# Context mixing, channel mixing, cross-attention and a top-2 expert layer

A Trainium2 kernel in raw Bass, and a series of changes to it. Each change is traced through the code, then its result is given.

Each engine runs its own instruction stream, and counting semaphores alone order them. A loop over `STEPS` staggers eight images through three normalised sublayers: the tensor engine fills PSUM banks, the scalar and vector engines read them, and Pool computes inverse deviations and clears buffers. In the attention part `scores` writes raw scores to `ring[j]`, the vector engine's `maxima` reduces them into `mx16`, and `weigh`, `spread_out` and `project` follow the exponentials. Pool's `scatter` sends normalised token rows, each with a row number and a weight behind its 256 channels, to `slots_dram` sorted by expert. The last part works through the slot tiles in turns of three and sums the expert outputs.

## The inputs

The reference program's inputs, by name, type and shape:

~~~text
x: float32 [8, 256, 256]
ctx_1024: float32 [8, 77, 256]
g_xattn: float32 [2]
g_ffn: float32 [2]
L0_ffn_W_r: float32 [256, 256]
L0_ffn_W_k: float32 [256, 256]
L0_ffn_W_v: float32 [256, 256]
L0_ffn_mu_r: float32 [256]
L0_ffn_mu_k: float32 [256]
L1_xattn_w_q: float32 [256, 256]
L1_xattn_b_q: float32 [256]
L1_xattn_w_kv: float32 [256, 512]
L1_xattn_b_kv: float32 [512]
L1_xattn_w_out: float32 [256, 256]
L1_xattn_b_out: float32 [256]
L1_ffn_Wg: float32 [8, 256]
L1_ffn_W1: float32 [8, 1024, 256]
L1_ffn_b1: float32 [8, 1024]
L1_ffn_Wo: float32 [256, 512]
L1_ffn_bo: float32 [256]
~~~

## The kernel

This version passes the check below. Parts that the changes do not touch are left out, as marked.

~~~python
from contextlib import ExitStack
import numpy as np
import concourse.bass as bass
from concourse import mybir
from concourse.alu_op_type import AluOpType as ALU
F32 = mybir.dt.float32
F32R = mybir.dt.float32r
BF16 = mybir.dt.bfloat16
U32 = mybir.dt.uint32
I32 = mybir.dt.int32
ACT = mybir.ActivationFunctionType
AX_X = mybir.AxisListType.X
P = 128
B, T, D = 8, 256, 256
KT = D // P
TT = T // P
C = 77
H, HD = 16, 16
HB = P // HD
QR = 32
NQ = P // QR
E, TOPK = 8, 2
F = 512
FT = F // P
IT = B // 2
EPS = 1e-5
CAP = B * T + P
TILES = (B * T * TOPK + E * (P - 1)) // P
IDLE = TILES - B * T * TOPK // P
SLOTS = E * CAP + IDLE * P
ROW = D + 16
WAYS = 3
TURNS = TILES // WAYS
assert TILES == WAYS * TURNS
EARLY = 2
assert WAYS * EARLY * P <= B * T * TOPK * (IT - 1) // IT - E * (P - 1)
QT = 4
CXB = 4
STEPS = 3 * B + 4
RANKS = 64
SMALL = 14
CLEARED = 11
def start(eng, *sems, value):
    for s in sems:
        for one in s if isinstance(s, list) else [s]:
            eng.sem_inc(one, value)
def this(i, w):
    return WAYS * i + w + 1 + WAYS
def before(i, w):
    return WAYS * i + w + 1
def after(eng, sem, count):
    if count > 0:
        eng.wait_ge(sem, count)
def image(n):
    return 0 <= n < B
class Steps:
    def __init__(self, eng, sem, base):
        self.eng, self.sem, self.base, self.n = eng, sem, base, 0
    def done(self, instruction):
        self.n += 1
        instruction.then_inc(self.sem, 1)
    def wait(self):
        self.eng.wait_ge(self.sem, self.base + self.n)
def build(nc, d, out):
    with ExitStack() as ctx:
        def sb(name, shape, dt=F32):
            return ctx.enter_context(nc.sbuf_tensor(name, shape, dt))
        def sem(name):
            return ctx.enter_context(nc.semaphore(name))
        def pair(make, name, *a):
            return [make(f"{name}{u}", *a) for u in range(2)]
        def sems(name, count):
            return [sem(f"{name}{k}") for k in range(count)]
        w_r, w_k, w_v, w_q, w_out = (sb(n, [P, KT, D]) for n in ("w_r", "w_k", "w_v", "w_q", "w_out"))
        w_kv = sb("w_kv", [P, KT, 2 * D])
        w_g = sb("w_g", [P, KT, E])
        w_o = sb("w_o", [P, FT, D])
        w_1 = sb("w_1", [P, E, KT, 2 * F])
        b_1 = sb("b_1", [P, E, 2 * F])
        chan = sb("chan", [P, 4, KT])
        rows = sb("rows", [P, 3, D])
        gates = sb("gates", [P, 4])
        tg = sb("tg", [P, 4])
        half_tg = sb("half_tg", [P, 1])
        ident = sb("ident", [P, P])
        tri_ones16 = sb("tri_ones16", [P, 2, P], BF16)
        ident16 = sb("ident16", [P, P], BF16)
        headmask = sb("headmask", [P, 2])
        negsel16 = sb("negsel16", [P, 2 * KT, C], BF16)
        onesel = sb("onesel", [C, 2 * KT, QR])
        spread = sb("spread", [P, KT, P])
        iotas = sb("iotas", [P, 2, E])
        tile_no = sb("tile_no", [1, TILES + 1])
        zeros = sb("zeros", [P, ROW])
        numbers = sb("numbers", [P, 1 + WAYS])
        carrier = sb("carrier", [P, 15])
        table_in = sb("table_in", [P, 1])
        stats = pair(sb, "stats", [P, TT, 6])
        mv = pair(sb, "mv", [P, TT, 2])
        rstd = pair(sb, "rstd", [P, TT])
        shift = pair(sb, "shift", [P, TT])
        cx = [sb(f"cx{k}", [C, D]) for k in range(CXB)]
        cxT = sb("cxT", [P, B, KT, C])
        aT = pair(sb, "aT", [P, KT, T])
        aTs = pair(sb, "aTs", [P, KT, T + 1])
        kT = pair(sb, "kT", [P, KT, C])
        vbd = pair(sb, "vbd", [C, H, QR])
        xr = pair(sb, "xr", [P, KT, T])
        xk = pair(sb, "xk", [P, KT, T])
        qT16 = pair(sb, "qT16", [P, KT, T], BF16)
        mx16 = pair(sb, "mx16", [P, TT, P], BF16)
        mT = pair(sb, "mT", [P, T], BF16)
        lower = b_1[:, 0:E // 2, :].rearrange("p e f -> p (e f)")
        diff = [lower[:, u * KT * T:(u + 1) * KT * T].rearrange("p (k t) -> p k t", k=KT) for u in range(2)]
        ge = [lower[0:C, (2 * KT + u) * T:(2 * KT + u + 1) * T] for u in range(2)]
        gT = [lower[0:C, (2 * KT + 2 + u) * T:(2 * KT + 3 + u) * T] for u in range(2)]
        probs = b_1[0:C, E // 2:E, :].rearrange("p e f -> p (e f)").rearrange("p (c h t) -> p c h t", h=2, t=T)
        z3own = pair(sb, "z3own", [P, TT, ROW])
        stats3 = pair(sb, "stats3", [P, TT, 6])
        mv3 = pair(sb, "mv3", [P, TT, 2])
        rstd3 = pair(sb, "rstd3", [P, TT])
        shift3 = pair(sb, "shift3", [P, TT])
        half_power = sb("half_power", [P, TT])
        lg = sb("lg", [P, 2 * TT, E])
        top = sb("top", [P, 2 * TT, 8])
        topi = sb("topi", [P, 2 * TT, 8], U32)
        topf = sb("topf", [P, TOPK, 2 * TT])
        dl = sb("dl", [P, 2 * TT, E + 1])
        el = sb("el", [P, 2 * TT, E + 1])
        zsum = sb("zsum", [P, 2 * TT])
        second1 = sb("second1", [P, 2 * TT])
        gden = sb("gden", [P, 2 * TT])
        wsum = pair(sb, "wsum", [P, 2 * TT])
        meta = sb("meta", [P, IT, TOPK, 2 * TT, 2])
        oh = sb("oh", [P, TOPK, 2 * TT, E])
        chosen = sb("chosen", [P, 2 * TT, E], BF16)
        pos = sb("pos", [P, 2 * TT, E])
        ohpos = sb("ohpos", [P, TOPK, 2 * TT, E])
        slotf = sb("slotf", [P, TOPK * 2 * TT])
        slot = pair(sb, "slot", [P, TOPK * 2 * TT], U32)
        fills = pair(sb, "fill", [P, E])
        xres = sb("xres", [P, B, TT, D])
        filled = sb("filled", [P, E])
        filled_i = sb("filled_i", [P, E], I32)
        fill_i = sb("fill_i", [1, E], I32)
        ntiles = sb("ntiles", [P, E])
        ones_row = sb("ones_row", [P, E])
        cum = sb("cum", [P, E])
        used = sb("used", [P, E + 1])
        step = sb("step", [P, E])
        cxT_flat = cxT[0:1, :, :, :].rearrange("p n k c -> p (n k c)")
        past, pastn = (cxT_flat[:, a * TILES * E:(a + 1) * TILES * E].rearrange("p (t e) -> p t e", e=E) for a in range(2))
        tile_e = sb("tile_e", [1, TILES])
        tile_c = sb("tile_c", [1, TILES])
        tile_w = sb("tile_w", [1, TILES], I32)
        tile_r = sb("tile_r", [1, TILES], I32)
        numbers_u = sb("numbers_u", [P, WAYS], U32)
        weight = sb("weight", [P, WAYS])
        until_last_loop = ExitStack()
        def early_sb(name, shape, dt=F32):
            return until_last_loop.enter_context(nc.sbuf_tensor(name, shape, dt))
        kbd = early_sb("kbd", [P, B, KT, 2, C])
        kbd16 = early_sb("kbd16", [P, B, KT, 2, C], BF16)
        z = pair(early_sb, "z", [P, TT, D])
        th = pair(early_sb, "th", [P, TT, D])
        kaz = pair(early_sb, "kaz", [P, TT, ROW])
        def flat(a):
            return a.rearrange("p a b -> p (a b)")
        ka = [flat(kaz[u][:, :, :])[:, 0:KT * T].rearrange("p (k t) -> p k t", k=KT) for u in range(2)]
        z3 = [z3own[0], z3own[1], kaz[0], kaz[1]]
        qT, zc = xk, xr
        attT = [aTs[u][:, :, 1:T + 1] for u in range(2)]
# ... lines 173 to 191 left out
        bank = [ctx.enter_context(nc.psum_tensor(f"bank{i}", [P, 512], F32)) for i in range(8)]
# ... lines 193 to 197 left out
        slots_dram = nc.dram_tensor("slots_dram", (SLOTS, ROW), F32, kind="Internal").ap()
        hidden_dram = nc.dram_tensor("hidden_dram", (TOPK * B * T + WAYS * P, F), F32, kind="Internal").ap()
# ... lines 200 to 227 left out
        y_out_done = pair(sem, "y_out_done")
        s_init, s_clear = sem("s_init"), sem("s_clear")
        block = ctx.enter_context(nc.Block())
        def halves(a):
            return a[:, :].rearrange("p (k t) -> p k t", k=KT)
        def pad(eng, experts):
            eng.wait_ge(s_clear, CLEARED)
            eng.wait_ge(fill_ready, 1)
            for e in experts:
                at = eng.value_load(fill_i[0:1, e:e + 1], min_val=0, max_val=E * CAP - P)
                eng.dma_start(slots_dram[bass.ds(at, P), :], zeros[:, :]).then_inc(pad_done, 16)
        def quadrant(j):
            return slice(QR * j, QR * (j + 1))
        def mix_out(n):
            return (gen[0], dens)[n % 2]
        def rank_bank(p):
            return gen[1] if p < IT - 1 else dens
        def sent_by(eng, counts, p):
            for u in range(2):
                after(eng, counts[u], 16 * TT * p)
# ... lines 248 to 251 left out
            def load_x(n):
                sp.dma_start(xres[:, n, :, :], d["x"][n, :, :].rearrange("(t p) d -> p t d", p=P)).then_inc(x_in[n], 16)
            def load_context(n):
                sp.dma_start(cxT[:, n, :, :], d["ctxT"][n, :, :].rearrange("(k p) c -> p k c", p=P)).then_inc(cx_in[n], 16)
                sp.dma_start(cx[n % CXB][:, :], d["ctx"][n, :, :]).then_inc(cx_in[n], 16)
# ... lines 257 to 317 left out
                    load_hidden(i + 1, TT + t)
                store(i, 0)
                for t in range(TT):
                    load_hidden(i + 2, t)
                store(i, 1)
            for t in range(TT):
                load_hidden(IT - 1, TT + t)
            for i in range(IT - 2, IT):
                for u in range(2):
                    store(i, u)
            for u in range(2):
                sp.wait_ge(y_out_done[u], 1 + 16 * IT)
        @block.gpsimd
        def _(pool):
            start(pool, number_ready, g_free, value=WAYS)
            start(pool, sum_ready, value=QT)
            pool.memset(half_power[:, :], -0.5).then_inc(s_init, 1)
            for u in range(2):
                pool.memset(aTs[u][:, :, 0:1], 0.0).then_inc(s_init, 1)
            pool.memset(zeros[:, :], 0.0).then_inc(s_clear, 1)
            pool.wait_ge(s_init, 3)
            steps = Steps(pool, pool_step, 0)
            def inverse_deviation(q):
                u = q % 2
                after(pool, var_ready, q + 1)
                after(pool, z_ready, q - 1)
                steps.done(pool.tensor_scalar(shift[u][:, :], mv[u][:, :, 0], -1.0, None, ALU.mult))
                steps.done(pool.tensor_tensor(rstd[u][:, :], mv[u][:, :, 1], half_power[:, :], ALU.pow))
                steps.wait()
                pool.tensor_tensor(shift[u][:, :], shift[u][:, :], rstd[u][:, :], ALU.mult)\
                    .then_inc(rstd_ready, 1)
            def keys(n):
                after(pool, kT_ready, n + 1)
                if n == 0:
                    pool.wait_ge(s_mid, 64)
                for k in range(KT):
                    for dst in (kbd16, kbd):
                        ins = pool.tensor_tensor(dst[:, n, k, :, :],
                                                 kT[n % 2][:, k, :].unsqueeze(1).to_broadcast([P, 2, C]),
                                                 headmask[:, :].unsqueeze(2).to_broadcast([P, 2, C]), ALU.mult)
                ins.then_inc(kbd_ready, 1)
            def clear():
                for u in range(2):
                    pool.memset(vbd[u][:, :, :], 0.0).then_inc(s_clear, 1)
                    pool.memset(mx16[u][:, :, :], 0.0).then_inc(s_clear, 1)
                    pool.memset(z3own[u][:, :, D:ROW], 0.0).then_inc(s_clear, 1)
                    pool.memset(kaz[u][:, 1, D:ROW], 0.0).then_inc(s_clear, 1)
                pool.memset(ones_row[:, :], 1.0).then_inc(s_clear, 1)
            def idle_rows():
                pool.wait_ge(s_small, 16 * SMALL)
                pool.wait_ge(s_clear, CLEARED - 1)
                pool.tensor_copy(zeros[:, D:D + 1], numbers[:, 0:1]).then_inc(s_clear, 1)
                pool.wait_ge(s_clear, CLEARED)
                for i in range(IDLE):
                    pool.dma_start(slots_dram[E * CAP + i * P:E * CAP + (i + 1) * P, :],
                                   zeros[:, :]).then_inc(s_idle, 16)
            def output_shift(n):
                after(pool, x2_done, n + 1)
                after(pool, z_ready, 2 * B + n + 1)
                after(pool, s_const, 4)
                pool.tensor_tensor(xres[:, n, :, :], xres[:, n, :, :],
                                   rows[:, 1, :].unsqueeze(1).to_broadcast([P, TT, D]), ALU.add).then_inc(bout_done, 1)
            def inverse_deviation3(n):
                u = n % 2
                after(pool, var3_ready, n + 1)
                after(pool, z3_ready, n - 1)
                steps.done(pool.tensor_scalar(shift3[u][:, :], mv3[u][:, :, 0], -1.0, None, ALU.mult))
                steps.done(pool.tensor_tensor(rstd3[u][:, :], mv3[u][:, :, 1], half_power[:, :], ALU.pow))
                steps.wait()
                pool.tensor_tensor(shift3[u][:, :], shift3[u][:, :], rstd3[u][:, :], ALU.mult)\
                    .then_inc(rstd3_ready, 1)
            def scatter(p, k):
                counts = (sent_first, sent)[k]
                after(pool, slot_ready, p + 1)
                after(pool, weights_ready, p + 1)
                for u in range(2):
                    if k == 1:
                        after(pool, sent_first[u], 16 * TT * (p + 1))
                    rows_u = z3[(2 * p + u) % 4]
                    after(pool, z3_ready, 2 * p + u + 1)
                    pool.tensor_tensor(rows_u[:, :, D:D + 2], meta[:, p, k, TT * u:TT * (u + 1), :],
                                       zeros[:, 0:2 * TT].rearrange("p (t c) -> p t c", t=TT), ALU.add)\
                        .then_inc(meta_put[u], 1)
                for u in range(2):
                    rows_u = z3[(2 * p + u) % 4]
                    pool.wait_ge(meta_put[u], TOPK * p + k + 1)
                    pool.tensor_tensor(carrier[:, 3 + u:4 + u], zeros[:, 0:1], zeros[:, 0:1], ALU.add)
                    for t in range(TT):
                        c = k * 2 * TT + TT * u + t
                        pool.indirect_dma_start(
                            out=slots_dram, out_offset=bass.IndirectOffsetOnAxis(ap=slot[p % 2][:, c:c + 1], axis=0),
                            in_=rows_u[:, t, :], in_offset=None).then_inc(counts[u], 16)
            def note(i, w):
                pool.wait_ge(sl_in[w], 1 + 16 * (i + 1))
                pool.wait_ge(gh_ready, before(i, w))
                pool.tensor_tensor(weight[:, w:w + 1], sl[w][:, D + 1:D + 2], zeros[:, 0:1], ALU.add)
                pool.tensor_scalar(number[w], sl[w][:, D:D + 1], numbers[:, 1 + w:2 + w], None,
                                   ALU.min).then_inc(number_ready, 1)
# ... lines 416 to 447 left out
            def free(i, w):
                pool.wait_ge(g_sent[w], 16 * (i + 1))
                pool.tensor_tensor(carrier[:, 12 + w:13 + w], zeros[:, 0:1], zeros[:, 0:1], ALU.add)\
                    .then_inc(g_free, 1)
# ... lines 452 to 471 left out
        def _(act):
# ... lines 473 to 478 left out
            def table(function):
                act.activation(table_in[:, :], gates[:, 0:1], function)
# ... lines 481 to 502 left out
            def gelu(n):
                after(act, h_ps, n + 1)
                after(act, g_ready, n - 1)
                act.activation(ge[n % 2], ring[n % 2][0:C, 0:T], ACT.Gelu).then_inc(ge_ready, 1)
# ... lines 507 to 525 left out
            def queries(n, dst, ready):
# ... lines 527 to 534 left out
                ins.then_inc(ready, 1)
            def maxima(n):
                after(act, mT_ps, n + 1)
                after(act, st_ps, 8 * (n - 1))
                act.activation(mT[n % 2][:, :], nums[:, 0:T], ACT.Copy).then_inc(mT_ready, 1)
# ... lines 540 to 569 left out
            for s in range(STEPS):
# ... lines 571 to 612 left out
                if image(m + 1):
                    maxima(m + 1)
            def take_in(i, w):
                act.wait_ge(slT_ps, this(i, w))
# ... lines 617 to 653 left out
        def _(pe):
# ... lines 655 to 727 left out
            def context_values(n):
# ... lines 729 to 734 left out
                ins.then_inc(v_ps, 1)
            def scores(n, t):
                u = n % 2
                after(pe, q16_ready, n + 1)
                after(pe, kbd_ready, n + 1)
                if n == 0:
                    after(pe, th_ready, B)
                    after(pe, rk_ready, B)
                for k in range(KT):
                    for j in range(NQ):
                        if k == 0 and t == 0:
                            after(pe, exp_done, 8 * (n - 1) + NQ + j + 1)
                        if k == 0 and t == 1:
                            after(pe, max_done, 8 * n + j + 1)
                        ins = pe.matmul(ring[j][:, k * 2 * C:(k + 1) * 2 * C], qT16[u][quadrant(j), k, t * P:(t + 1) * P],
                                        kbd16[quadrant(j), n, k, :, :].rearrange("p m c -> p (m c)"), start=True, stop=True)
                        if k == KT - 1:
                            ins.then_inc(s_ps, 1)
            def maxima(n):
                after(pe, max_done, 8 * n + 8)
                after(pe, aT_ready, 2 * B + min(n + 2, B))
                after(pe, num_ready, n)
                for t in range(TT):
                    ins = pe.matmul(nums[:, t * P:(t + 1) * P], mx16[n % 2][:, t, :], ident16[:, :], start=True, stop=True)
                ins.then_inc(mT_ps, 1)
# ... lines 760 to 775 left out
            def weigh(n, k):
                u = n % 2
                after(pe, exp_done, 8 * n + NQ * (k + 1))
                if k == 0:
                    after(pe, yb_ready, B)
                    after(pe, v_ready, min(n + 2, B))
                    after(pe, lg_taken, n - 1)
                for m in range(2):
                    for j in range(NQ):
                        ins = pe.matmul(dens[quadrant(j), 0:T], onesel[:, 2 * k + m, :], probs[:, NQ * k + j, m, :],
                                        start=(k == 0 and m == 0), stop=(k == 1 and m == 1))
                if k == 1:
                    ins.then_inc(den_ps, 1)
                for m in range(2):
                    for j in range(NQ):
                        ins = pe.matmul(nums[quadrant(j), k * T:(k + 1) * T], vbd[u][:, HB * k + 2 * j + m, :],
                                        probs[:, NQ * k + j, m, :], start=(m == 0), stop=(m == 1))
                ins.then_inc(pv_done, 1)
            def spread_out(n):
                after(pe, rden_ready, n + 1)
                after(pe, x3_done, n)
                after(pe, yb_ready, B)
                for k in range(KT):
                    ins = pe.matmul(gen[0][:, k * T:(k + 1) * T], spread[:, k, :], rden, start=True, stop=True)
                ins.then_inc(spread_ps, 1)
            def project(n):
                after(pe, attT_ready, n + 1)
                by_token(halves(gen[0]), attT[n % 2], w_out).then_inc(out_ps, 1)
            def transpose3(n):
                after(pe, z3_ready, n + 1)
                after(pe, q16_ready, min(n + 3, B))
                after(pe, q_ready, min(n + 3, B))
                after(pe, rank_taken, n // 2)
                after(pe, aT3_ready, n)
                transposes(halves(gen[1]), z3[n % 4]).then_inc(z3T_ps, 1)
            def logits(n):
                after(pe, aT3_ready, n + 1)
                after(pe, rden_ready, min(n + 2, B))
                after(pe, lg_taken, n)
                for t in range(TT):
                    for kt in range(KT):
                        ins = pe.matmul(dens[:, t * E:(t + 1) * E], zc[n % 2][:, kt, t * P:(t + 1) * P], w_g[:, kt, :],
                                        start=(kt == 0), stop=(kt == KT - 1))
                ins.then_inc(lg_ps, 1)
            def ranks_of(p):
                after(pe, oh_ready, p + 1)
                after(pe, q_ready, min(2 * p + 5, B))
                after(pe, q16_ready, min(2 * p + 5, B))
                after(pe, aT3_ready, min(2 * p + 2, B))
                after(pe, lg_taken, min(2 * p + 2, B))
                for t in range(2 * TT + 1):
                    dst = rank_bank(p)[:, RANKS + t * E:RANKS + (t + 1) * E]
                    for a in range(t):
                        ins = pe.matmul(dst, tri_ones16[:, 1, :], chosen[:, a, :], start=(a == 0), stop=(a == 2 * TT - 1))
                    if t < 2 * TT:
                        ins = pe.matmul(dst, tri_ones16[:, 0, :], chosen[:, t, :], start=(t == 0), stop=True)
                ins.then_inc(rank_ps, 1)
            for s in range(STEPS):
                if image(s - 1):
                    transpose(s - 1)
                    context_keys(s - 1)
                    hidden_of(s - 1)
                if image(s - 2):
                    mixed_in(s - 2)
                r = s - B - 2
                if r == 0:
                    pe.wait_ge(s_mid, 64)
                if image(r):
                    key(r)
                    receptance(r)
                    value(r)
                if image(r + 2):
                    transpose(B + r + 2)
                m = s - 2 * B - 2
                if m == -2:
                    pe.wait_ge(s_small, 16 * SMALL)
                if image(m):
                    less_maxima(m, 0)
                if image(m - 1):
                    project(m - 1)
                if image(m):
                    less_maxima(m, 1)
                for p in range(IT - 1):
                    if m == 2 * p + 3:
                        ranks_of(p)
                if image(m):
                    weigh(m, 0)
                    weigh(m, 1)
                if image(m + 1):
                    scores(m + 1, 0)
                if image(m - 1):
                    transpose3(m - 1)
                if image(m):
                    spread_out(m)
                if image(m + 1):
                    scores(m + 1, 1)
                if image(m - 1):
                    logits(m - 1)
                if image(m + 2):
                    transpose(2 * B + m + 2)
                    context_values(m + 2)
                if image(m + 1):
                    maxima(m + 1)
                if image(m + 2):
                    queries(m + 2)
            pe.wait_ge(early_ready, 1)
            pe.wait_ge(s_w1, 16 * E)
            pe.wait_ge(x3_done, B)
            def take_in(i, w):
                pe.wait_ge(sl_in[w], 1 + 16 * (i + 1))
                pe.wait_ge(slT_ready, before(i, w))
                for kt in range(KT):
                    ins = pe.transpose(slT_bank[w][:, kt * P:(kt + 1) * P], sl[w][:, kt * P:(kt + 1) * P], ident[:, :])
                ins.then_inc(slT_ps, 1)
            def hidden(i, w, between):
                e = pe.value_load(tile_w[0:1, bass.ds(WAYS * i + w, 1)], min_val=0, max_val=E - 1)
                pe.wait_ge(slT_ready, this(i, w))
                pe.wait_ge(gh_ready, before(i, w))
                for m in (1, 0):
                    for kt in range(KT):
                        ins = pe.matmul(hid[w][m][:, :], slT[w][:, kt, :],
                                        w_1[:, bass.ds(e, 1), kt, m * F:(m + 1) * F].rearrange("p e f -> p (e f)"),
                                        start=(kt == 0), stop=(kt == KT - 1))
                    ins.then_inc(hh_ps, 1)
                    if m == 1:
                        between()
            def slot_turn(i, more):
                for w in range(WAYS):
                    hidden(i, w, lambda: take_in(i, w + 1) if w < WAYS - 1 else take_in(i + 1, 0) if more else None)
            take_in(0, 0)
            hidden(0, 0, lambda: take_in(0, 1))
            ranks_of(IT - 1)
            hidden(0, 1, lambda: take_in(0, 2))
            pe.wait_ge(rank_taken, IT)
            hidden(0, 2, lambda: take_in(1, 0))
            for i in range(1, EARLY):
                slot_turn(i, True)
            pe.wait_ge(tab_ready, 1)
            with pe.Fori(EARLY, TURNS - 1) as i:
                slot_turn(i, True)
            slot_turn(TURNS - 1, False)
            def transpose_sum(i, q):
# ... lines 918 to 948 left out
        def _(dve):
# ... lines 950 to 952 left out
            def residual(n):
                return flat(xres[:, n, :, :])
# ... lines 955 to 967 left out
                    dve.wait_ge(x_in[n], 16)
                elif stage == 1:
                    after(dve, x1_done, n + 1)
                else:
                    after(dve, x2_done, n + 1)
                after(dve, rstd_ready, q - 1)
                after(dve, z_ready, q - 1)
                statistics(xres[:, n, :, :], stats[q % 2], mv[q % 2], var_ready)
            def gate(n):
                u = n % 2
                after(dve, ge_ready, n + 1)
                after(dve, o_ps, n - 1)
                dve.tensor_tensor(gT[u], ge[u], ring[u][0:C, 0:T], ALU.mult).then_inc(g_ready, 1)
            def mixed_in(n):
                after(dve, o_ps, n + 1)
                after(dve, z_ready, n + 1)
                dve.scalar_tensor_tensor(residual(n), ring[2 + n % 2][:, :], tg[:, 0:1], residual(n),
                                         ALU.mult, ALU.add).then_inc(x1_done, 1)
            def shift_mix(n):
                u = n % 2
                after(dve, aT_ready, B + n + 1)
                after(dve, xr_ready, n - 1)
                cur, prev = aTs[u][:, :, 1:T + 1], aTs[u][:, :, 0:T]
                c.done(dve.tensor_tensor(diff[u], cur, prev, ALU.subtract))
                c.wait()
                for dst, m, ready, read in ((xk, 1, xk_ready, kk_ps), (xr, 0, xr_ready, r_ps)):
                    after(dve, read, n - 1)
                    for k in range(KT):
                        ins = dve.scalar_tensor_tensor(dst[u][:, k, :], diff[u][:, k, :], chan[:, m, k:k + 1],
                                                       prev[:, k, :], ALU.mult, ALU.add)
                    ins.then_inc(ready, 1)
            def received(n):
                u = n % 2
                after(dve, y_ps, n + 1)
                after(dve, th_ready, n + 1)
                dve.scalar_tensor_tensor(flat(th[u][:, :, :]), flat(th[u][:, :, :]), 1.0, mix_out(n)[:, :],
                                         ALU.add, ALU.mult).then_inc(yb_ready, 1)
                after(dve, yb_ready, n + 1)
                after(dve, z_ready, B + n + 1)
                dve.scalar_tensor_tensor(residual(n), flat(th[u][:, :, :]), half_tg[:, 0:1], residual(n),
                                         ALU.mult, ALU.add).then_inc(x2_done, 1)
            def values(n):
                u = n % 2
                after(dve, v_ps, n + 1)
                after(dve, pv_done, KT * (n - 1))
                if n == 0:
                    dve.wait_ge(s_clear, CLEARED - 1)
                from_ps, bias, to = (a.rearrange("p (j c) -> p j c", j=HB) for a in (
                    dens[0:C, D:2 * D], rows[0:C, 0, :], flat(vbd[u][:, :, :])))
                for m in range(2):
                    ins = dve.tensor_tensor(to[:, :, m * (QR + HD):m * (QR + HD) + HD], from_ps[:, :, m * HD:(m + 1) * HD],
                                            bias[:, :, m * HD:(m + 1) * HD], ALU.add)
                ins.then_inc(v_ready, 1)
            def maxima(n, t):
                after(dve, mT_ps, n - 1)
                for j in range(NQ):
                    after(dve, s_ps, 8 * n + NQ * t + j + 1)
                    dve.tensor_reduce(mx16[n % 2][:, t, QR * j:QR * j + 2 * KT],
                                      ring[j][:, 0:2 * KT * C].rearrange("p (h c) -> p h c", h=2 * KT),
                                      AX_X, ALU.max).then_inc(max_done, 1)
            def denominators(n):
                after(dve, den_ps, n + 1)
                after(dve, spread_ps, n)
                after(dve, x2_done, B)
                dve.reciprocal(rden, dens[:, 0:T]).then_inc(rden_ready, 1)
            def attended(n):
                after(dve, spread_ps, n + 1)
                after(dve, num_ready, n + 1)
                after(dve, out_ps, n - 1)
                dve.tensor_tensor(attT[n % 2], num, halves(gen[0]), ALU.mult).then_inc(attT_ready, 1)
            def added(n):
                after(dve, out_ps, n + 1)
                after(dve, bout_done, n + 1)
                dve.scalar_tensor_tensor(residual(n), gen[0][:, :], tg[:, 2:3], residual(n),
                                         ALU.mult, ALU.add).then_inc(x3_done, 1)
                after(dve, x3_done, n + 1)
                after(dve, rstd3_ready, n - 1)
                after(dve, z3_ready, n - 1)
                statistics(xres[:, n, :, :], stats3[n % 2], mv3[n % 2], var3_ready)
            def take_logits(n):
                after(dve, lg_ps, n + 1)
                after(dve, v_ps, min(n + 4, B))
                dve.tensor_copy(flat(lg[:, TT * (n % 2):TT * (n % 2 + 1), :]), dens[:, 0:TT * E]).then_inc(lg_taken, 1)
            def choose(p):
                after(dve, lg_taken, 2 * p + 2)
                dve.memset(carrier[:, 0:1], 0.0)
                for t in range(2 * TT):
                    c.done(dve.max(top[:, t, :], lg[:, t, :]))
                c.wait()
                after(dve, el_ready, p)
                dve.tensor_tensor(dl[:, :, 0:E], lg[:, :, :], top[:, :, 0:1].to_broadcast([P, 2 * TT, E]), ALU.subtract)
                dve.tensor_tensor(dl[:, :, E], top[:, :, 1], top[:, :, 0], ALU.subtract).then_inc(dl_ready, 1)
                for t in range(2 * TT):
# ... lines 1061 to 1071 left out
            def place(p):
                old, new = fills[p % 2], fills[(p + 1) % 2]
                after(dve, rank_ps, p + 1)
                c.done(dve.tensor_tensor(pos[:, :, :], rank_bank(p)[:, RANKS:RANKS + 2 * TT * E].rearrange(
                    "p (t e) -> p t e", e=E), old[:, :].unsqueeze(1).to_broadcast([P, 2 * TT, E]), ALU.add))
                c.done(dve.tensor_tensor(new[:, :], rank_bank(p)[:, RANKS + 2 * TT * E:RANKS + (2 * TT + 1) * E],
                                         old[:, :], ALU.add))
                c.wait()
                dve.tensor_tensor(carrier[:, 1:2], carrier[:, 0:1], carrier[:, 0:1], ALU.add).then_inc(rank_taken, 1)
                for k in range(TOPK):
                    c.done(dve.tensor_tensor(ohpos[:, k, :, :], oh[:, k, :, :], pos[:, :, :], ALU.mult))
                c.wait()
                c.done(dve.tensor_reduce(slotf[:, :], ohpos[:, :, :, :].rearrange("p k t e -> p (k t) e"), AX_X, ALU.add))
                c.wait()
                sent_by(dve, sent_first, p - 1)
                sent_by(dve, sent, p - 1)
                dve.tensor_copy(slot[p % 2][:, :], slotf[:, :]).then_inc(slot_ready, 1)
            def weights(p):
                after(dve, el_ready, p + 1)
                second = el[:, :, E]
                c.done(dve.tensor_reduce(zsum[:, :], el[:, :, 0:E], AX_X, ALU.add))
                c.done(dve.tensor_scalar(second1[:, :], second, 1.0, None, ALU.add))
                c.wait()
                c.done(dve.scalar_tensor_tensor(zsum[:, :], zsum[:, :], 1e-9, second1[:, :], ALU.mult, ALU.add))
                c.wait()
                c.done(dve.reciprocal(gden[:, :], zsum[:, :]))
                c.wait()
                dve.tensor_scalar(meta[:, p, 0, :, 1], gden[:, :], tg[:, 3:4], None, ALU.mult)
                dve.tensor_tensor(wsum[p % 2][:, :], second1[:, :], gden[:, :], ALU.mult)
                dve.scalar_tensor_tensor(meta[:, p, 1, :, 1], gden[:, :], tg[:, 3:4], second, ALU.mult, ALU.mult)\
                    .then_inc(weights_ready, 1)
# ... lines 1103 to 1145 left out
                c.done(dve.tensor_tensor(used[:, 0:E], ntiles[:, :], cum[:, :], ALU.subtract))
                c.wait()
                c.done(dve.tensor_scalar(used[:, 0:E], used[:, 0:E], float(WAYS * EARLY), 0.0, ALU.add, ALU.max))
                c.wait()
                c.done(dve.tensor_tensor(used[:, 0:E], used[:, 0:E], ntiles[:, :], ALU.min))
                c.wait()
                dve.tensor_copy(filled[:, :], ntiles[:, :]).then_inc(early_ready, 1)
            tab = Steps(dve, tab_step, 0)
            for s in range(STEPS):
                if image(s):
                    moments(s)
                if s == 0:
                    dve.wait_ge(s_first, 64)
                    dve.wait_ge(s_tg, 1)
                    dve.tensor_scalar(half_tg[:, :], tg[:, 1:2], 0.5, None, ALU.mult).then_inc(s_const, 1)
                if image(s - 2):
                    gate(s - 2)
                if image(s - 3):
                    mixed_in(s - 3)
                r = s - B - 2
                if image(r - 1):
                    received(r - 1)
                if image(r + 2):
                    moments(B + r + 2)
                if image(r + 1):
                    shift_mix(r + 1)
                if r == 3:
                    dve.wait_ge(s_small, 16 * SMALL)
                    dve.tensor_copy(fills[0][:, :], iotas[:, 1, :]).then_inc(s_const, 1)
                    dve.tensor_scalar(rows[:, 1, :], rows[:, 1, :], tg[:, 2:3], None, ALU.mult).then_inc(s_const, 1)
                    dve.tensor_scalar(rows[:, 2, :], rows[:, 2, :], tg[:, 3:4], None, ALU.mult).then_inc(s_const, 1)
                    dve.wait_ge(s_const, 4)
                m = s - 2 * B - 2
                if image(m + 1):
                    values(m + 1)
                if image(m + 2):
                    moments(2 * B + m + 2)
                for p in range(IT):
                    if m == 2 * p + 3:
                        choose(p)
                if image(m - 1):
                    added(m - 1)
                for p in range(IT):
                    if m == 2 * p + 3:
                        place(p)
                        weights(p)
                if image(m):
                    denominators(m)
                for t in range(TT):
                    if image(m + 1):
                        maxima(m + 1, t)
                if image(m):
                    attended(m)
                if image(m - 1):
                    take_logits(m - 1)
                for p in range(IT - 1):
                    if m == 2 * p + 4:
                        output_bias(p)
                if m == B - 1:
                    early_table(tab, fills[(IT - 1) % 2])
            fill = fills[IT % 2]
            dve.tensor_copy(fill_i[:, :], fill[0:1, :]).then_inc(fill_ready, 1)
            tiles_filled(tab, fill, P - 1)
            tab.done(dve.tensor_tensor(ntiles[:, :], ntiles[:, :], used[:, 0:E], ALU.subtract))
            tab.wait()
            tab.done(dve.tensor_tensor(step[:, :], ntiles[:, :], used[:, 0:E], ALU.add))
            tab.wait()
            tab.done(dve.tensor_tensor(step[:, :], step[:, :], used[:, 1:E + 1], ALU.subtract))
            tab.wait()
            table(tab, WAYS * EARLY, TILES - WAYS * EARLY)
            dve.tensor_copy(filled[:, :], ntiles[:, :]).then_inc(tab_ready, 1)
            output_bias(IT - 1)
            dve.wait_ge(s_b1, 32)
            dve.wait_ge(tab_ready, 1)
            with dve.Fori(0, TURNS) as i:
                for w in range(WAYS):
                    e = dve.value_load(tile_w[0:1, bass.ds(WAYS * i + w, 1)], min_val=0, max_val=E - 1)
                    bias = [b_1[:, bass.ds(e, 1), m * F:(m + 1) * F].rearrange("p e f -> p (e f)") for m in range(2)]
                    dve.wait_ge(hh_ps, 2 * WAYS * i + 2 * w + 1)
                    dve.wait_ge(sig_ready, before(i, w))
                    dve.tensor_tensor(gate_h[w], hid[w][1][:, :], bias[1], ALU.add).then_inc(gate_ready, 1)
                    dve.wait_ge(hh_ps, 2 * WAYS * i + 2 * w + 2)
                    dve.tensor_tensor(val_h[w], hid[w][0][:, :], bias[0], ALU.add).then_inc(val_ready, 1)
                    dve.wait_ge(val_ready, this(i, w))
                    dve.wait_ge(sig_ready, this(i, w))
                    dve.wait_ge(number_ready, this(i, w))
                    dve.wait_ge(g_free, before(i, w))
                    dve.scalar_tensor_tensor(g_h[w], val_h[w], weight[:, w:w + 1], sig_h[w], ALU.mult, ALU.mult)\
                        .then_inc(gh_ready, 1)
            dve.wait_ge(w_o_hi_ready, 1)
            dve.tensor_tensor(w_o_lo[:, :, :], w_o[:, :, :], w_o_hi[:, :, :], ALU.subtract).then_inc(w_o_lo_ready, 1)
            def low_part(i, q):
                dve.wait_ge(sumT_ready, QT * i + q + 1 + QT)
                dve.wait_ge(out4_ps, QT * i + q + 1)
                dve.tensor_tensor(sumT_lo[q][:, :, :], sum_bank[q][:, :].rearrange("p (a b) -> p a b", a=FT),
                                  sumT_hi[q][:, :, :], ALU.subtract).then_inc(sumT_lo_ready, 1)
            def finish(i, q):
# ... lines 1243 to 1258 left out
def kernel(x, ctx_1024, g_xattn, g_ffn, L0_ffn_W_r, L0_ffn_W_k, L0_ffn_W_v, L0_ffn_mu_r, L0_ffn_mu_k,
# ... lines 1260 to 1264 left out
    def blocks(w):
        w = np.asarray(w)
        return np.ascontiguousarray(w.reshape(-1, P, w.shape[1]).transpose(1, 0, 2))
    def every(a):
        a = np.asarray(a)
        return np.ascontiguousarray(np.broadcast_to(a[None], (P,) + a.shape))
    def per_channel(a):
        return np.asarray(a).reshape(KT, P).T
# ... lines 1273 to 1318 left out
    for name, a in arrays.items():
        feed[f"in_{name}"] = a
        d[name] = nc.dram_tensor(f"in_{name}", a.shape, mybir.dt.from_np(a.dtype), kind="ExternalInput").ap()
    out = nc.dram_tensor("out_0_dram", (B, T, D), F32, kind="ExternalOutput").ap()
# ... lines 1323 to 1325 left out
~~~

## The check

Each version is built for the chip and then run in the instruction-level simulator with its race detector on. The run must end, and the outputs must be finite and agree with the reference within bounds. A version can fail by a data race (a PSUM bank conflict among them), a semaphore race, a deadlock, NaN or inf, wrong values, a read of memory that it has not written, or a refusal by the build. The simulator fills memory that was never written with NaN and refuses most reads of bytes that still belong to an earlier tile.

## Change 1, to the kernel above

~~~diff
--- before.py
+++ after.py
@@ -1189,11 +1189,12 @@
                     if m == 2 * p + 3:
                         place(p)
                         weights(p)
+                if image(m + 1):
+                    maxima(m + 1, 0)
                 if image(m):
                     denominators(m)
-                for t in range(TT):
-                    if image(m + 1):
-                        maxima(m + 1, t)
+                if image(m + 1):
+                    maxima(m + 1, 1)
                 if image(m):
                     attended(m)
                 if image(m - 1):
~~~

In the vector engine's step loop, the change places `maxima(m + 1, 0)` before `denominators(m)` and leaves `maxima(m + 1, 1)` after it. Two things are to be checked: whether the `s_ps` counts that `maxima(m + 1, 0)` awaits are reached without `rden_ready` for image `m`, and whether the `mT_ps` wait in `maxima` still protects `mx16` from being overwritten before it is read.

`maxima(n, t)` awaits `after(dve, s_ps, 8 * n + NQ * t + j + 1)`; for `n = m + 1` and `t = 0` the counts are 8m + 9 to 8m + 12, one from each `j` of `scores(m + 1, 0)`. On the tensor engine that call follows `weigh(m, 1)` and precedes `spread_out(m)`, where `after(pe, rden_ready, n + 1)` stands. `weigh` needs `v_ready` up to m + 2, given by `values(m + 1)` earlier in the vector step, and `lg_taken` m - 1, from the step before. From image 1 on, the call's own waits are `exp_done` counts that `weigh(m, 1)` already awaits, and queries and keys that the tensor engine issues in earlier steps. The counts therefore arrive without `rden_ready` for image `m`. `denominators(m)` comes next and releases `spread_out(m)`, then `scores(m + 1, 1)`, then `maxima(m + 1, 1)`.

The tensor engine's `maxima(n - 2)` reads `mx16[n % 2]`, and its last matmul raises `mT_ps` to n - 1. Matmuls complete in program order, so that count covers both reads. Each vector call begins with `after(dve, mT_ps, n - 1)`, wherever it stands. `t = 0` still precedes `t = 1`, so `max_done` keeps its order and `scores(m + 1, 1)` rewrites `ring[j]` only after its first reduction.

Verdict: it passes the check.

Result: the version passed the check.

## Change 2, to the kernel above

~~~diff
--- before.py
+++ after.py
@@ -39,7 +39,7 @@
 STEPS = 3 * B + 4
 RANKS = 64
 SMALL = 14
-CLEARED = 11
+CLEARED = 9
 def start(eng, *sems, value):
     for s in sems:
         for one in s if isinstance(s, list) else [s]:
~~~

The change lowers `CLEARED` from 11 to 9, and with it every wait on `s_clear` written in terms of that constant. Two things are to be checked: whether `s_clear` reaches 9 only after the `tensor_copy` into `zeros[:, D:D + 1]`, which the DMAs of `idle_rows` and `pad` send, and whether a count of 8 in `values` covers the memsets of `vbd` and `mx16`.

Pool adds one to `s_clear` for `zeros`, four per `u` in `clear` and one for `ones_row`, ten in all; the `tensor_copy` in `idle_rows` adds the eleventh. The memsets stand ahead of the copy, since the kernel's wait for 10 on that same queue could not otherwise be met. With `CLEARED` at 9, the copy awaits 8 and the DMAs behind it await 9. The ninth increment is the memset of `kaz[1][:, 1, D:ROW]`, two places before the copy.

The DMA reads `zeros[:, :]`, 272 columns, including column 256 that the copy writes. The Trainium skill, "GPSIMD Engine Reference", says that completion gates only what waits on an instruction's semaphore; here no wait reaches the copy's count. `pad` has lost the same cover in its `s_clear` wait.

`values` now awaits 8. The `vbd` memsets are increments 2 and 6, those of `mx16` 3 and 7, so that place holds. The DMA in `idle_rows` races with the copy.

Verdict: it fails with a data race.

Result: the version failed with a data race.

~~~text
RaceCondition: Single-core race (core 0)
READ(zeros) without proper synchronization with prior op WRITE(zeros) which is Pool instruction #93, but this READ is only synchronized with Pool instructions through #91. The current op is SDMA packets on SWDGE queue 0 (qPoolDynamic) engines 0,1,2,3,4,5,6,7,8,9,10,11,12,13,14,15 (#0 on engine 0).
Prior Instruction I-631 :  PL TensorCopy wait:S[s_clear]>=8 out=[dt.float32@zeros_set+256:[[272, 128], [1, 1]]] in=[dt.float32@numbers_set:[[4, 128], [1, 1]]]  update:S[s_clear]++1
Current Instruction I-633 :  PL DMACopy wait:S[s_clear]>=9 out=[dt.float32@slots_dram_set+4734976:[[272, 128], [1, 272]]] in=[dt.float32@zeros_set:[[272, 128], [1, 272]]] queue=qPoolDynamic mode=Copy oob_is_err=True cce_op=AluOpType.bypass single_packet=False ant_dge_precooked=False  update:S[s_idle]+=16
~~~

## Change 3, to the kernel above

~~~diff
--- before.py
+++ after.py
@@ -365,7 +365,7 @@
                 pool.memset(ones_row[:, :], 1.0).then_inc(s_clear, 1)
             def idle_rows():
                 pool.wait_ge(s_small, 16 * SMALL)
-                pool.wait_ge(s_clear, CLEARED - 1)
+                pool.wait_ge(s_clear, 8)
                 pool.tensor_copy(zeros[:, D:D + 1], numbers[:, 0:1]).then_inc(s_clear, 1)
                 pool.wait_ge(s_clear, CLEARED)
                 for i in range(IDLE):
~~~

The change lowers the `s_clear` wait ahead of the `tensor_copy` in `idle_rows` from `CLEARED - 1` to 8. Two things are to be checked: whether a count of 8 guarantees that the memset of `zeros` is complete before the copy writes `zeros[:, D:D + 1]`, and whether the waits for `CLEARED` and `CLEARED - 1` elsewhere still cover every write they guard.

`pool.memset(zeros[:, :], 0.0).then_inc(s_clear, 1)` is the first increment; `clear` adds nine, the eighth overall being `z3own[1]`. Each Q7 core starts a Pool instruction after finishing its share of the one before, and an instruction completes when all eight cores are done, so the increments come in queue order. A count of 8 therefore contains the `zeros` memset. The two memsets that may still be running, of `kaz[1][:, 1, D:ROW]` and `ones_row`, touch neither `numbers` nor `zeros`, and `pool.wait_ge(s_small, 16 * SMALL)` still stands before the copy's source is read.

The copy's own increment remains the eleventh. `pool.wait_ge(s_clear, CLEARED)` in `idle_rows` and `eng.wait_ge(s_clear, CLEARED)` in `pad` ask for 11, all there are, so every DMA out of `zeros` follows the copy. `values` asks for 10. On every core the copy is queued behind `ones_row`, so its increment cannot take that memset's place; 10 still means all ten memsets, `vbd` and `mx16` included.

Verdict: it passes the check.

Result: the version passed the check.

## Change 4, on top of change 3

~~~diff
--- before.py
+++ after.py
@@ -39,7 +39,7 @@
 STEPS = 3 * B + 4
 RANKS = 64
 SMALL = 14
-CLEARED = 11
+CLEARED = 9
 def start(eng, *sems, value):
     for s in sems:
         for one in s if isinstance(s, list) else [s]:
@@ -361,7 +361,6 @@
                     pool.memset(vbd[u][:, :, :], 0.0).then_inc(s_clear, 1)
                     pool.memset(mx16[u][:, :, :], 0.0).then_inc(s_clear, 1)
                     pool.memset(z3own[u][:, :, D:ROW], 0.0).then_inc(s_clear, 1)
-                    pool.memset(kaz[u][:, 1, D:ROW], 0.0).then_inc(s_clear, 1)
                 pool.memset(ones_row[:, :], 1.0).then_inc(s_clear, 1)
             def idle_rows():
                 pool.wait_ge(s_small, 16 * SMALL)
@@ -1011,7 +1010,7 @@
                 after(dve, v_ps, n + 1)
                 after(dve, pv_done, KT * (n - 1))
                 if n == 0:
-                    dve.wait_ge(s_clear, CLEARED - 1)
+                    dve.wait_ge(s_clear, 8)
                 from_ps, bias, to = (a.rearrange("p (j c) -> p j c", j=HB) for a in (
                     dens[0:C, D:2 * D], rows[0:C, 0, :], flat(vbd[u][:, :, :])))
                 for m in range(2):
~~~

The change removes the memset of `kaz[u][:, 1, D:ROW]`, sets `CLEARED` to 9 and makes `values` wait for 8 on `s_clear`. Two things are to be checked: whether every column of `kaz[u][:, 1, D:ROW]` that `scatter` sends is written by something else, and whether the counts 8 and 9 still cover the `vbd` memsets and the copy into `zeros`.

`scatter` sends `in_=rows_u[:, t, :]`, all `ROW` = 272 columns, and `z3 = [z3own[0], z3own[1], kaz[0], kaz[1]]` makes `kaz[0]` the source for `p = 1`, `u = 0`. The view `ka[0]` spans the first 512 of its 544 flat elements: the whole row of `t = 0`, and columns 0 to 239 of `t = 1`. A normalised token has the 256 columns of `xres`, and `scatter` itself fills `D:D + 2`. Columns 258 to 271 of `t = 1` lie outside all three; the deleted memset covered those 14. The DMA for `t = 1` reads them unwritten. `take_in` and `note` use columns 0 to 257, so on a chip these leftovers would do no harm there; the check's rule on unwritten memory is what breaks.

The counts agree with the shorter list: `zeros` 1, three per `u` up to 7, `ones_row` 8, the copy 9. `values` at 8 follows `mx16[1]`, the sixth, and the DMAs out of `zeros` at 9 follow the copy. The version stops at the send from `kaz[0]`.

Verdict: it reads memory that it has not written, or goes out of bounds.

Result: the version read memory that it had not written, or went out of bounds.

~~~text
RuntimeError: Attempt to read data for sbuf tensor kaz0 (id: 118) accessed memory that's partially uninitialized
~~~

## Change 5, to the kernel above

~~~diff
--- before.py
+++ after.py
@@ -1011,7 +1011,7 @@
                 after(dve, v_ps, n + 1)
                 after(dve, pv_done, KT * (n - 1))
                 if n == 0:
-                    dve.wait_ge(s_clear, CLEARED - 1)
+                    dve.wait_ge(s_clear, 8)
                 from_ps, bias, to = (a.rearrange("p (j c) -> p j c", j=HB) for a in (
                     dens[0:C, D:2 * D], rows[0:C, 0, :], flat(vbd[u][:, :, :])))
                 for m in range(2):
~~~

The change lowers the `s_clear` wait at the first call of `values` from `CLEARED - 1` to 8. Two things are to be checked: whether any vector-engine use of `ones_row`, the last buffer `clear` sets, is ordered after its memset by some other wait, and whether the memsets of `vbd` and `mx16` are all among the first eight increments of `s_clear`.

`ones_row` is the tenth increment of `s_clear`, beyond the new count. In step m = 1 the vector engine's `moments(2 * B + m + 2)` has q = 19 and runs `after(dve, rstd_ready, q - 1)`, a wait for 18. Pool's `inverse_deviation(17)` gives that count, after awaiting `var_ready` 18 from `moments(17)`, which follows `values(0)` in step m = -1. As `values(0)` needs the eighth memset, Pool issues it before `inverse_deviation(17)`, and `clear` places the last two directly behind it. Each Q7 core works in order, so `rstd_ready` 18 implies that `ones_row` is set. No printed line reads `ones_row`, which has one column per expert; the expert work begins with `choose(0)` at m = 3 and `early_table` at m = 7, both behind that wait.

The increments run `zeros` 1, `vbd[0]` 2, `mx16[0]` 3, `z3own[0]` 4, `kaz[0]` 5, `vbd[1]` 6, `mx16[1]` 7, `z3own[1]` 8. A wait for 8 covers both pairs, and `maxima(0, 0)` follows `values(0)` on the same engine. The tail of `kaz[1]`, the ninth, is sent by Pool behind `meta_put`, which a later Pool instruction raises.

Verdict: it passes the check.

Result: the version passed the check.
